# A change to a kernel

A Trainium2 kernel in raw Bass. Each change is traced through the code before it is run; then its result is given, and at the end why.

## The inputs

From the reference program:

~~~python
kernel_name = 'mk_xattn_ffn_d1_seqx_r8_26cd4e'
~~~

The reference program's inputs, by name, type and shape:

~~~text
x: float32 [8, 128, 128]
ctx_1024: float32 [8, 77, 128]
L0_xattn_wq: float32 [128, 128]
L0_xattn_wk: float32 [128, 128]
L0_xattn_wv: float32 [128, 128]
L0_xattn_wproj: float32 [128, 128]
L0_ffn_gate_w: float32 [32, 128]
L0_ffn_gate_bias: float32 [32]
L0_ffn_expert_gate: float32 [32, 64, 128]
L0_ffn_expert_up: float32 [32, 64, 128]
L0_ffn_expert_down: float32 [32, 128, 64]
L0_ffn_shared_gate: float32 [128, 128]
L0_ffn_shared_up: float32 [128, 128]
L0_ffn_shared_down: float32 [128, 128]
~~~

## The kernel

This version passes the check below. Parts that the changes do not touch are left out, as marked.

~~~python
from contextlib import ExitStack
import concourse.bass as bass
from concourse import mybir
ALU = mybir.AluOpType
ACT = mybir.ActivationFunctionType
AX = mybir.AxisListType
F32 = mybir.dt.float32
I32 = mybir.dt.int32
BF16 = mybir.dt.bfloat16
F16 = mybir.dt.float16
P = 128
D = 128
B, S, SKV = 8, 128, 77
NH, HD = 16, 8
HALVES = 2
BH = B // HALVES * NH
TOK = B // HALVES * S
KV = B // HALVES * SKV
RR = S // NH
RL = TOK // P
C = D // HD
NKEY = SKV * C
CH = 4
# ... lines 24 to 30 stand in the diff
PAIRS = NE // 2
UNITS = PAIRS + 1
# ... lines 33 to 46 stand in the diff
    with ExitStack() as ctx:
        def sb(name, shape, dt=F32):
            return ctx.enter_context(nc.sbuf_tensor(name, shape, dt))
        def sem(name):
            return ctx.enter_context(nc.semaphore(name))
        x_sb = sb("x_sb", [P, HALVES, RL, D])
        ctx_sb = sb("ctx_sb", [P, HALVES, KV])
        wat = sb("wat", [P, 4, D])
        gw = sb("gw", [P, NE])
        gb = sb("gb", [P, NE])
        egu = sb("egu", [P, 2, UNITS, P])
        eds = sb("eds", [P, UNITS, P])
        VS = eds[0:B * HD].rearrange("p u m -> p (u m)")[:, 0:NKEY].rearrange("p (c n) -> p c n", c=C)
        cf = sb("cf", [P, P + NG * NG])
        cb = sb("cb", [P, P + CH * SKV], BF16)
        ch = sb("ch", [P, P], F16)
        sel = sb("sel", [3 * NE, PAIRS, P], BF16)
        identf = cf[:, 0:P]
# ... lines 65 to 77 stand in the diff
        lnv = sb("lnv", [P, HALVES * RL])
        lni = sb("lni", [P, HALVES * RL], I32)
        lny = sb("lny", [P, HALVES * RL])
        lnt = sb("lnt", [P, HALVES * RL])
        xn = sb("xn", [P, HALVES * RL, D])
        xn2 = xn[:, :, :].rearrange("p (f r) d -> p f r d", f=HALVES)
        y = xn2
        xnT = sb("xnT", [P, HALVES, TOK])
        xn2T = xnT
# ... lines 87 to 99 stand in the diff
        mx = sb("mx", [P, BUF, CB * CH])
        Ph = sb("Ph", [P, BUF, CB, CH, SKV], F16)
        Pl = sb("Pl", [P, BUF, CB, CH, SKV], F16)
        PT = sb("PT", [SKV, 2, 2, CB * CH * P], F16)
        osum = sb("osum", [P, 2, CB * CH, HD])
        oden = sb("oden", [P, 2, CB * CH])
        On = QT[:, :].rearrange("p f a n -> p (f a n)").bitcast(F32)[:, 0:HALVES * HD * BH]\
            .rearrange("p (f e n) -> p f e n", f=HALVES, e=HD)
        CT = sb("CT", [P, HALVES, RR, BH])
        x1 = sb("x1", [P, HALVES, RL, D])
        bias12 = sb("bias12", [P, 1])
        ge = sb("ge", [P, RL, NE])
        gs = sb("gs", [P, RL, NE])
        gsc = sb("gsc", [P, RL, NE])
        th = sb("th", [P, 6, RL * NG * 4])
        grp = sb("grp", [P, RL, NG])
        cmp = sb("cmp", [P, 3, RL, NG, NG])
        gcnt = sb("gcnt", [P, RL, NG])
        msk = sb("msk", [P, RL, NE])
        top8 = sb("top8", [P, RL, 8])
        repl = sb("repl", [P, RL, NE])
        wgt = sb("wgt", [P, RL, NE])
        wsum = sb("wsum", [P, RL])
        w3 = sb("w3", [P, RL, 3, NE], BF16)
        wres = sb("wres", [P, RL, NE])
        W3T = sb("W3T", [3 * NE, HALVES, TOK], BF16)
        flat = egu[:, :, :, :].rearrange("p k u m -> p (k u m)")
        sg, h1, hw = (flat[:, 2 * TOK * i:2 * TOK * (i + 1)].rearrange("p (b n) -> p b n", b=2) for i in range(3))
        yT = flat[:, 6 * TOK:7 * TOK]
# ... lines 129 to 141 stand in the diff
        wfac_ready = sem("wfac_ready")
        whigh_ready = sem("whigh_ready")
        wlow_ready = sem("wlow_ready")
        xn_ready = sem("xn_ready")
        xnT_psum = sem("xnT_psum")
        xnT_ready = sem("xnT_ready")
        k_psum = sem("k_psum")
        v_psum = sem("v_psum")
        q_psum = sem("q_psum")
# ... lines 151 to 161 stand in the diff
        k_ordered = sem("k_ordered")
        v_ordered = sem("v_ordered")
        vT_psum = sem("vT_psum")
        v_split = sem("v_split")
# ... lines 166 to 174 left out
        proj_psum = sem("proj_psum")
        xn2_ready = sem("xn2_ready")
        xn2T_psum = sem("xn2T_psum")
        xn2T_ready = sem("xn2T_ready")
        xlow_ready = sem("xlow_ready")
# ... lines 180 to 185 left out
        u_psum = sem("u_psum")
        wb_psum = sem("wb_psum")
        silu_ready = sem("silu_ready")
        h_ready = sem("h_ready")
        down_done = sem("down_done")
        yT_ready = sem("yT_ready")
        y_psum = sem("y_psum")
        y_ready = sem("y_ready")
        s_out = sem("s_out")
# ... lines 195 to 221 stand in the diff
                sp.wait_ge(q_dram, 16 * (hf + 1))
                sp.dma_start(QS[:, hf].rearrange("p c n -> p (c n)"),
# ... lines 224 to 233 stand in the diff
            sp.wait_ge(v_ordered, 1)
            sp.dma_start(eds[:, :, :], ed).then_inc(s_ed, 16)
            for hf in range(HALVES):
                sp.wait_ge(o_ready, CHUNKS * (hf + 1))
                sp.dma_start(od[hf].rearrange("c r e n -> (c r) e n"), On[:, hf]).then_inc(o_dram, 16)
                sp.wait_ge(o_dram, 16 * (hf + 1))
                sp.dma_start(CT[:, hf], od[hf].rearrange("c r e n -> e c r n")).then_inc(c_spread[hf], 16)
            for hf in range(HALVES):
                sp.wait_ge(y_ready, hf + 1)
                for rh in range(2):
                    sp.dma_start(token_view(out, hf, rh), y[64 * rh:64 * rh + 64, hf]).then_inc(s_out, 16)
            sp.wait_ge(s_out, 16 * 2 * HALVES)
        @block.gpsimd
        def _(pool):
# ... lines 248 to 283 stand in the diff
                if t >= BUF:
                    act.wait_ge(pT_psum, t - BUF + 1)
                    act.wait_ge(low_ready, t - BUF + 1)
                b = t % BUF
# ... lines 288 to 297 stand in the diff
                    act.wait_ge(xn2T_psum, hf + 1)
                    nc.scalar.copy(xn2T[:, hf], ps[:, MISC, :])
                    nc.scalar.mul(xh[:, hf], ps[:, MISC, :], XSCALE).then_inc(xn2T_ready, 1)
                if at == step["logits"]:
                    act.wait_ge(logits_psum, hf + 1)
                    if hf:
                        act.wait_ge(w3_ready, hf)
                    nc.scalar.activation(ge[:, :, :], ps[:, MISC, 0:RL * NE].rearrange("p (r e) -> p r e", e=NE),
                                         ACT.Exp, scale=-1.0).then_inc(gexp_ready, 1)
                if at == step.get("w3", NT):
                    act.wait_ge(w3T_psum, hf + 1)
# ... lines 309 to 321 stand in the diff
                if t + 1 < NT:
                    exps(t + 1)
                act.wait_ge(pT_psum, t + 1)
# ... lines 325 to 332 stand in the diff
                for u in range(UNITS):
                    n = hf * UNITS + u
                    act.wait_ge(g_psum, n + 1)
                    if n >= 2:
                        act.wait_ge(h_ready, n - 1)
                    nc.scalar.activation(sg[:, n % 2], ps[:, n % 2, :], ACT.Silu, scale=winv[:, 0:1]).then_inc(silu_ready, 1)
                    if hf == 0:
                        post(1, u)
                act.wait_ge(down_done, UNITS * (hf + 1))
                nc.scalar.copy(yT[:, :], ps[:, 6, :]).then_inc(yT_ready, 1)
        @block.vector
        def _(v):
            steps = [0]
            def link(ins):
# ... lines 347 to 368 stand in the diff
                link(nc.vector.tensor_copy(hi, src))
                link(nc.vector.tensor_tensor(tmp, src, hi, ALU.subtract))
                link(nc.vector.tensor_copy(mid, tmp))
# ... lines 372 to 378 stand in the diff
            def values_split(bank):
                src = ps[0:SKV, 4 + bank, :].rearrange("p (h b e) -> p h b e", h=NH // 2, b=B)
                part = [VV[:, :].rearrange("p (b h) k -> p h b k", h=NH)[:, NH // 2 * bank:NH // 2 * (bank + 1), :, HD * k:HD * (k + 1)]
                        for k in range(3)]
                tmp = res[0:SKV, 0:TOK].rearrange("p (h b e) -> p h b e", h=NH // 2, b=B)
                split3(part[0], part[1], part[2], src, tmp).then_inc(v_split, 1)
                v.wait_ge(v_split, bank + 1)
# ... lines 386 to 392 stand in the diff
                if t >= BUF:
                    v.wait_ge(exps_ready, t - BUF + 1)
                sc = ps[:, 2 * (t % 2):2 * (t % 2) + 2, 0:CH * SKV].rearrange("p g (i j) -> p g i j", j=SKV)
                m = mx[:, t % BUF].rearrange("p (g i) -> p g i", g=CB)
                link(nc.vector.tensor_reduce(m, sc, axis=AX.X, op=ALU.max))
                nc.vector.tensor_tensor(Sm[:, t % BUF], sc, m.unsqueeze(3).broadcast_to([P, CB, CH, SKV]),
                                        ALU.subtract).then_inc(scores_used, 1)
            def evacuate(t):
# ... lines 401 to 403 left out
                nc.vector.tensor_copy(PT[:, t % 2, 1, :].bitcast(F32), ps[0:SKV, 5, :]).then_inc(pT_low, 1)
            def divide(t):
# ... lines 406 to 414 left out
                nc.vector.tensor_tensor(On[:, hf, :, n * k:n * (k + 1)].rearrange("p e i -> p i e"), s,
                                        d.unsqueeze(2).broadcast_to([P, n, HD]), ALU.mult).then_inc(o_ready, 1)
            def weight_factors():
                v.wait_ge(wall_ready, 1)
                link(nc.vector.tensor_scalar(wpow[:, :], wall[:, :], 2.0 ** -60, None, ALU.max))
                link(nc.vector.tensor_scalar(wpow[:, :].bitcast(I32), wpow[:, :].bitcast(I32), 0x7F800000, None,
                                             ALU.bitwise_and))
                nc.vector.tensor_scalar(winv[:, :], wpow[:, :], 1.0 / (WSCALE * XSCALE), None, ALU.mult)
                link(nc.vector.reciprocal(wfac[:, :], wpow[:, :]))
# ... lines 424 to 432 stand in the diff
                k = 0
                while n >= 1:
                    a, b = hi[:, :, 0:n], hi[:, :, n:2 * n]
                    nh = th[:, 2 * (k % 2), 0:RL * NG * n].rearrange("p (q n) -> p q n", n=n)
                    nl = th[:, 2 * (k % 2) + 1, 0:RL * NG * n].rearrange("p (q n) -> p q n", n=n)
                    tl = th[:, 4, 0:RL * NG * n].rearrange("p (q n) -> p q n", n=n)
# ... lines 439 to 560 stand in the diff
        @block.tensor
        def _(pe):
            mm = nc.tensor.matmul
            pe.wait_ge(s_ctx, 32)
            for hf in range(HALVES):
                i = mm(ps[:, 4 + hf, 0:KV], wat[:, 2], ctx_sb[:, hf], start=True, stop=True)
            i.then_inc(v_psum, 1)
            for hf in range(HALVES):
# ... lines 569 to 580 stand in the diff
                pe.wait_ge(v_ordered, 1)
                for h in range(NH):
                    i = nc.tensor.transpose(ps[0:SKV, 4 + h // 8, 64 * (h % 8):64 * (h % 8) + 64],
                                            VR[:, SKV * h:SKV * (h + 1)], identf[0:B * HD, 0:B * HD])
                i.then_inc(vT_psum, 1)
            def scores(t):
                hf, k = t // CHUNKS, t % CHUNKS
                if t >= 2:
# ... lines 589 to 595 stand in the diff
                    for i in range(CH):
                        n = CH * (CB * k + g) + i
                        h = n % NH
                        last = mm(ps[:, bank, SKV * i:SKV * (i + 1)], QS[:, hf, :, n],
                                  KR[:, hf * (B // HALVES) + n // NH, SKV * h:SKV * (h + 1)], start=False, stop=(i == CH - 1))
# ... lines 601 to 606 stand in the diff
                for part, src in ((0, Ph), (1, Pl)):
                    for q in range(CB * CH):
                        last = nc.tensor.transpose(ps[0:SKV, 4 + part, 64 * q:64 * (q + 1)].bitcast(F16),
                                                   src[:, t % BUF, q // CH, q % CH, :], ch[:, :])
                last.then_inc(pT_psum, 1)
            def weigh(t):
                hf, k = t // CHUNKS, t % CHUNKS
                pe.wait_ge(pT_high, t + 1)
# ... lines 615 to 620 stand in the diff
                                  VV[:, CB * CH * t + q, :], start=(part == 0), stop=(part == 1))
                last.then_inc(pv_ready, 1)
            def post(hf, at):
                step = POST[hf]
                if at == step["proj"]:
                    pe.wait_ge(c_spread[hf], 16)
                    for r in range(RL):
                        last = mm(ps[:, MISC, P * r:P * (r + 1)],
                                  CT[:, hf, 2 * r:2 * r + 2, :].rearrange("p r n -> p (r n)"), wat[:, 3],
                                  start=True, stop=True)
                    last.then_inc(proj_psum, 1)
                if at == step["turn"]:
                    pe.wait_ge(xn2_ready, hf + 1)
                    for r in range(RL):
                        last = nc.tensor.transpose(ps[:, MISC, P * r:P * (r + 1)], xn2[:, hf, r], identf)
                    last.then_inc(xn2T_psum, 1)
                if at == step["logits"]:
                    pe.wait_ge(s_gw, 48)
                    pe.wait_ge(xlow_ready, hf + 1)
                    for r in range(RL):
                        last = mm(ps[:, MISC, NE * r:NE * (r + 1)], xn2T[:, hf, P * r:P * (r + 1)], gw[:, :],
                                  start=True, stop=True)
                    last.then_inc(logits_psum, 1)
                if at == step.get("w3", NT):
                    pe.wait_ge(w3_ready, hf + 1)
                    for r in range(RL):
# ... lines 647 to 656 stand in the diff
                if t + 2 < NT:
                    scores(t + 2)
                turn(t)
                if t >= 1:
                    weigh(t - 1)
                post(0, t)
# ... lines 663 to 669 stand in the diff
                hf, u = n // UNITS, n % UNITS
                if u == 0 and hf:
                    pe.wait_ge(w3T_ready, 2)
                for k, ready in ((0, g_psum), (1, u_psum)):
                    if n >= 2:
                        pe.wait_ge(h_ready if k else silu_ready, n - 1)
                    w, wlo = wh[:, k, P * u:P * (u + 1)], wl[:, k, P * u:P * (u + 1)]
# ... lines 677 to 679 left out
                    mm(o, wlo, xh[:, hf], start=False, stop=True).then_inc(ready, 1)
                if u < PAIRS:
                    mm(ps[:, 4 + n % 2, :], sel[:, u], W3T[:, hf], start=True, stop=True).then_inc(wb_psum, 1)
            def down(n):
# ... lines 684 to 687 left out
                mm(ps[:, 6, :], eds[:, u], hw[:, n % 2], start=(u == 0), stop=(u == UNITS - 1)).then_inc(down_done, 1)
# ... lines 689 to 702 left out
def kernel(x, ctx_1024, L0_xattn_wq, L0_xattn_wk, L0_xattn_wv, L0_xattn_wproj, L0_ffn_gate_w, L0_ffn_gate_bias,
# ... lines 704 to 721 left out
    eg = rows(L0_ffn_expert_gate, L0_ffn_shared_gate)
    eu = rows(L0_ffn_expert_up, L0_ffn_shared_up)
# ... lines 724 to 731 left out
    low = np.tril(np.ones((NG, NG)), -1).reshape(1, -1).repeat(P, 0)
# ... lines 733 to 744 left out
~~~

## The check

Each version is built for the chip and then run in the instruction-level simulator with its race detector on. The run must end, and the outputs must be finite and agree with the reference within bounds. A version can fail by a data race, a semaphore race, a deadlock, NaN or inf, wrong values, a read of memory that it has not written, or a refusal by the build. The simulator fills memory that was never written with NaN and refuses most reads of bytes that still belong to an earlier tile.

## Change 1, to the kernel above

~~~diff
--- before.py
+++ after.py
@@ -24,7 +24,7 @@
 CB = 2
 CHUNKS = BH // (CH * CB)
 NT = HALVES * CHUNKS
-BUF = 4
+BUF = 3
 NE = 32
 NG = 4
 TOPK = 8
@@ -33,14 +33,14 @@
 ROUTED_SCALING = 2.5
 EPS = 1e-5
 XSCALE = 4096.0
-WSCALE = 8192.0
+WSCALE = 16384.0
 SCALE = float(HD) ** -0.5
 LN4096 = 8.317766166719343
 PARTS = 3
 ROWS = PARTS * PARTS * HD
 VC = 3 * HD + 1
 def block_kernel(nc, x, ctxT, wattn, gwT, gbias, eg, eu, ed, cf32, cbf16, cf16, csel, out):
-    kd = nc.dram_tensor("kd", (PARTS, HD, C, HALVES * KV), BF16).ap()
+    kd = nc.dram_tensor("kd", (HALVES, PARTS, HD, C, KV), BF16).ap()
     vd = nc.dram_tensor("vd", (B, HD, C, SKV), F32).ap()
     qd = nc.dram_tensor("qd", (HALVES, PARTS, HD, C, TOK), BF16).ap()
     od = nc.dram_tensor("od", (HALVES, C, RR, HD, BH), F32).ap()
@@ -65,13 +65,14 @@
         lower = cf[:, P:P + NG * NG]
         identb = cb[:, 0:P]
         maskneg = cb[:, P:P + CH * SKV]
-        wmax = sb("wmax", [P, 2])
         wall = sb("wall", [P, 2])
         wpow = sb("wpow", [P, 2])
         wfac = sb("wfac", [P, 2])
         winv = sb("winv", [P, 2])
         wh = sb("wh", [P, 2, UNITS * P], F16)
         wl = sb("wl", [P, 2, UNITS * P], F16)
+        wmax = sb("wmax", [P, 2])
+        wabs = wl[:, :, :].rearrange("p k n -> p (k n)").bitcast(F32)
         wsc = egu[:, :, :, :].rearrange("p k u m -> p k (u m)")
         stats = sb("stats", [P, HALVES * RL, 6])
         mv = sb("mv", [P, HALVES * RL, 2])
@@ -87,13 +88,14 @@
         xh = sb("xh", [P, HALVES, TOK], F16)
         xl = sb("xl", [P, HALVES, TOK], F16)
         QT = sb("QT", [P, HALVES, PARTS, TOK], BF16)
-        KT = sb("KT", [P, PARTS, HALVES * KV], BF16)
+        KT = sb("KT", [P, HALVES, PARTS, KV], BF16)
         VT = sb("VT", [P, HALVES * KV])
         res = sb("res", [P, HALVES * KV])
         QS = sb("QS", [ROWS, HALVES, C * RR, BH], BF16)
-        early = sb("early", [P, 2, BUF, CB, CH, SKV])
-        Sm, P32 = early[:, 0], early[:, 1]
-        KS = early[0:ROWS].rearrange("p a b g i j -> p (a b g i j)").bitcast(BF16).rearrange("p (c n) -> p c n", c=C)
+        KS = sb("KS", [P, HALVES, C, KV], BF16)
+        P32 = KS[:, 0].rearrange("p c n -> p (c n)").bitcast(F32)[:, 0:BUF * CB * CH * SKV]\
+            .rearrange("p (b g i j) -> p b g i j", b=BUF, g=CB, i=CH)
+        Sm = sb("Sm", [P, BUF, CB, CH, SKV])
         KR = sb("KR", [ROWS, B, NKEY], BF16)
         VR = sb("VR", [B * HD, NKEY])
         VV = sb("VV", [SKV, B * NH, VC], BF16)
@@ -129,13 +131,14 @@
         ps = ctx.enter_context(nc.psum_tensor("ps", [P, 8, 512], F32))
         MISC = 7
         s_cf = sem("s_cf")
-        s_x = sem("s_x")
+        s_x = [sem(f"s_x{i}") for i in range(HALVES)]
         s_ctx = sem("s_ctx")
         s_gw = sem("s_gw")
         s_egu = sem("s_egu")
         s_ed = sem("s_ed")
         s_cb = sem("s_cb")
         consts_set = sem("consts_set")
+        k1_ordered = sem("k1_ordered")
         dve = sem("dve")
         wmax_ready = sem("wmax_ready")
         wall_ready = sem("wall_ready")
@@ -151,11 +154,11 @@
         k_split = sem("k_split")
         v_copied = sem("v_copied")
         q_split = sem("q_split")
-        k_dram = sem("k_dram")
+        k_dram = [sem(f"k_dram{i}") for i in range(HALVES)]
         v_dram = sem("v_dram")
         q_dram = sem("q_dram")
         o_dram = sem("o_dram")
-        k_spread = sem("k_spread")
+        k_spread = [sem(f"k_spread{i}") for i in range(HALVES)]
         v_spread = sem("v_spread")
         q_spread = [sem(f"q_spread{i}") for i in range(HALVES)]
         c_spread = [sem(f"c_spread{i}") for i in range(HALVES)]
@@ -195,27 +198,34 @@
         def token_view(t, hf, rh):
             v = t.rearrange("(f n) s d -> f (n s) d", f=HALVES)[hf]
             return v.rearrange("(a h l) d -> h a l d", h=2, l=RL)[rh]
+        W0, WN = 5, 8
+        PER_OP, PER_OP1 = 4, 6
         POST = {0: dict(spread=9, proj=11, norm=11, turn=12, low=13, logits=13, gate=14),
-                1: dict(spread=1, proj=3, norm=3, turn=5, low=6, logits=6, gate=7, w3=11)}
+                1: dict(spread=1, proj=3, norm=3, turn=7, low=8, logits=8, gate=9, w3=14)}
         block = ctx.enter_context(nc.Block())
         @block.sync
         def _(sp):
             for hf in range(HALVES):
                 for rh in range(2):
-                    sp.dma_start(x_sb[64 * rh:64 * rh + 64, hf], token_view(x, hf, rh)).then_inc(s_x, 16)
+                    sp.dma_start(x_sb[64 * rh:64 * rh + 64, hf], token_view(x, hf, rh)).then_inc(s_x[hf], 16)
             sp.dma_start(ctx_sb[:, :, :], ctxT).then_inc(s_ctx, 16)
             sp.dma_start(wat[:, :, :], wattn).then_inc(s_ctx, 16)
             sp.dma_start(cf[:, :], cf32).then_inc(s_cf, 16)
+            for k, src in ((0, eg), (1, eu)):
+                sp.dma_start(egu[:, k], src).then_inc(s_egu, 16)
             sp.wait_ge(v_copied, 1)
             sp.dma_start(vd.rearrange("b e c n -> (e c) b n"), VT[:, :]).then_inc(v_dram, 16)
             sp.wait_ge(k_split, 1)
-            sp.dma_start(kd.rearrange("a e c n -> (e c) a n"), KT[:, :, :]).then_inc(k_dram, 16)
+            for hf in range(HALVES):
+                sp.dma_start(kd[hf].rearrange("a e c n -> (e c) a n"), KT[:, hf]).then_inc(k_dram[hf], 16)
             sp.wait_ge(v_dram, 16)
             sp.dma_start(VS, vd.rearrange("b e c n -> (b e) c n")).then_inc(v_spread, 16)
-            sp.wait_ge(k_dram, 16)
-            for i in range(PARTS):
-                sp.dma_start(KS[PARTS * HD * i:PARTS * HD * (i + 1)].rearrange("p c n -> p (c n)"),
-                             kd.rearrange("a e c n -> e a (c n)")).then_inc(k_spread, 16)
+            def spread_keys(hf):
+                sp.wait_ge(k_dram[hf], 16)
+                for i in range(PARTS):
+                    sp.dma_start(KS[PARTS * HD * i:PARTS * HD * (i + 1), hf].rearrange("p c n -> p (c n)"),
+                                 kd[hf].rearrange("a e c n -> e a (c n)")).then_inc(k_spread[hf], 16)
+            spread_keys(0)
             for hf in range(HALVES):
                 sp.wait_ge(q_split, hf + 1)
                 sp.dma_start(qd[hf].rearrange("a e c n -> (e c) a n"), QT[:, hf]).then_inc(q_dram, 16)
@@ -224,10 +234,9 @@
                              qd[hf].rearrange("a e c n -> (a e) (c n)").unsqueeze(1)
                              .broadcast_to([PARTS * HD, PARTS, C * TOK])).then_inc(q_spread[hf], 16)
                 if hf == 0:
+                    spread_keys(1)
                     sp.dma_start(cb[:, :], cbf16).then_inc(s_cb, 16)
                     sp.dma_start(ch[:, :], cf16).then_inc(s_cb, 16)
-            for k, src in ((0, eg), (1, eu)):
-                sp.dma_start(egu[:, k], src).then_inc(s_egu, 16)
             sp.dma_start(gw[:, :], gwT).then_inc(s_gw, 16)
             sp.dma_start(gb[:, :], gbias.partition_broadcast(P)).then_inc(s_gw, 16)
             sp.dma_start(sel[:, :, :], csel).then_inc(s_gw, 16)
@@ -248,36 +257,42 @@
             nc.gpsimd.memset(bias12[:, :], LN4096).then_inc(consts_set, 1)
             pool.wait_ge(consts_set, 1)
             nc.gpsimd.memset(VV[:, :, VC - 1:VC], 1.0).then_inc(consts_set, 1)
+            pool.wait_ge(wmax_ready, 2)
+            nc.gpsimd.partition_all_reduce(wall[:, :], wmax[:, :], P, bass.bass_isa.ReduceOp.max).then_inc(wall_ready, 1)
+            pool.wait_ge(wall_ready, 1)
+            pool.wait_ge(k_spread[1], 16 * PARTS)
+            done = 0
             for t in range(NT):
                 pool.wait_ge(exps_ready, t + 1)
-                if t == 0:
-                    pool.wait_ge(consts_set, 2)
-                else:
+                if t:
                     pool.wait_ge(low_ready, t)
                 if t >= BUF:
                     pool.wait_ge(pT_psum, t - BUF + 1)
                 nc.gpsimd.tensor_tensor(Pl[:, t % BUF], P32[:, t % BUF], Ph[:, t % BUF], ALU.subtract)\
                     .then_inc(low_ready, 1)
-                if t == 2:
-                    pool.wait_ge(wmax_ready, 1)
+                if t < 6:
+                    b, a = 4 + t // 3, 26 * (t % 3)
+                    e = min(a + 26, SKV)
                     pool.wait_ge(low_ready, t + 1)
-                    nc.gpsimd.partition_all_reduce(wall[:, :], wmax[:, :], P, bass.bass_isa.ReduceOp.max)\
-                        .then_inc(wall_ready, 1)
-                    pool.wait_ge(wall_ready, 1)
-                if 5 <= t < 5 + 2 * 5:
-                    k, f = (t - 5) // 5, (t - 5) % 5
-                    a, b = f * UNITS * P // 5, min((f + 1) * UNITS * P // 5, UNITS * P)
-                    pool.wait_ge(whigh_ready, k + 1)
+                    nc.gpsimd.tensor_copy(KR[:, b, C * a:C * e].rearrange("p (r c) -> p r c", c=C),
+                                          KS[0:ROWS, 1, :, SKV * (b - 4) + a:SKV * (b - 4) + e].rearrange("p c r -> p r c"))\
+                        .then_inc(k1_ordered, 1)
+                    pool.wait_ge(k1_ordered, t + 1)
+                if W0 + 1 <= t < W0 + 1 + WN:
+                    f = t - W0 - 1
+                    a, b = f * UNITS * P // WN, (f + 1) * UNITS * P // WN
+                    pool.wait_ge(whigh_ready, f + 1)
                     pool.wait_ge(low_ready, t + 1)
-                    nc.gpsimd.tensor_tensor(wl[:, k, a:b], wsc[:, k, a:b], wh[:, k, a:b], ALU.subtract)\
+                    nc.gpsimd.tensor_tensor(wl[:, :, a:b], wsc[:, :, a:b], wh[:, :, a:b], ALU.subtract)\
                         .then_inc(wlow_ready, 1)
-                    pool.wait_ge(wlow_ready, t - 4)
+                    pool.wait_ge(wlow_ready, f + 1)
         @block.scalar
         def _(act):
             def key_order(batches):
                 for b in batches:
+                    n = SKV * (b % 4)
                     i = nc.scalar.copy(KR[:, b].rearrange("p (r c) -> p r c", c=C),
-                                       KS[:, :, SKV * b:SKV * (b + 1)].rearrange("p c r -> p r c"))
+                                       KS[0:ROWS, b // 4, :, n:n + SKV].rearrange("p c r -> p r c"))
                 i.then_inc(k_ordered, 1)
             def exps(t):
                 act.wait_ge(scores_used, t + 1)
@@ -288,10 +303,12 @@
                 nc.scalar.activation(Ph[:, b], Sm[:, b], ACT.Exp, bias=bias12[:, 0:1], scale=SCALE)
                 nc.scalar.activation(P32[:, b], Sm[:, b], ACT.Exp, bias=bias12[:, 0:1], scale=SCALE)\
                     .then_inc(exps_ready, 1)
-            def weights_high(k):
-                act.wait_ge(wfac_ready, 1)
-                nc.scalar.activation(wh[:, k, :], wsc[:, k, :], ACT.Copy, scale=wfac[:, k:k + 1])
-                nc.scalar.activation(wsc[:, k, :], wsc[:, k, :], ACT.Copy, scale=wfac[:, k:k + 1]).then_inc(whigh_ready, 1)
+            def weights_high(f):
+                a, b = f * UNITS * P // WN, (f + 1) * UNITS * P // WN
+                for k in range(2):
+                    nc.scalar.activation(wh[:, k, a:b], wsc[:, k, a:b], ACT.Copy, scale=wfac[:, k:k + 1])
+                    i = nc.scalar.activation(wsc[:, k, a:b], wsc[:, k, a:b], ACT.Copy, scale=wfac[:, k:k + 1])
+                i.then_inc(whigh_ready, 1)
             def post(hf, at):
                 step = POST[hf]
                 if at == step["turn"]:
@@ -309,13 +326,20 @@
                     nc.scalar.copy(W3T[:, hf], ps[0:3 * NE, MISC, 0:TOK // 2].bitcast(BF16)).then_inc(w3T_ready, 1)
             act.wait_ge(v_psum, 1)
             nc.scalar.copy(VT[:, :].rearrange("p (f n) -> p f n", f=HALVES), ps[:, 4:6, 0:KV]).then_inc(v_copied, 1)
-            for hf in range(HALVES):
+            def rows_turned(hf):
                 act.wait_ge(xnT_psum, hf + 1)
-                nc.scalar.copy(xnT[:, hf], ps[:, hf, :]).then_inc(xnT_ready, 1)
+                nc.scalar.copy(xnT[:, hf], ps[:, 3 * hf, :]).then_inc(xnT_ready, 1)
+            rows_turned(0)
+            act.wait_ge(s_egu, 32)
+            for k in range(2):
+                if k:
+                    act.wait_ge(wmax_ready, k)
+                nc.scalar.activation(wabs, wsc[:, k], ACT.Abs, accum_out=wmax[:, k:k + 1]).then_inc(wmax_ready, 1)
             act.wait_ge(v_spread, 16)
             nc.scalar.copy(VR[:, :].rearrange("p (r c) -> p r c", c=C), VS.rearrange("p c r -> p r c")).then_inc(v_ordered, 1)
-            act.wait_ge(k_spread, 16 * PARTS)
-            key_order(range(1, B, 2))
+            act.wait_ge(k_spread[0], 16 * PARTS)
+            key_order([2, 3])
+            rows_turned(1)
             act.wait_ge(consts_set, 1)
             exps(0)
             for t in range(NT):
@@ -325,8 +349,13 @@
                 if t >= 2:
                     act.wait_ge(pv_ready, t - 1)
                 nc.scalar.copy(PT[:, t % 2, 0, :].bitcast(F32), ps[0:SKV, 4, :]).then_inc(pT_high, 1)
-                if t in (3, 5):
-                    weights_high((t - 3) // 2)
+                if t in (0, 2):
+                    act.wait_ge(k_spread[1], 16 * PARTS)
+                    key_order([6 + t // 2])
+                if t == W0:
+                    act.wait_ge(wfac_ready, 1)
+                if W0 <= t < W0 + WN:
+                    weights_high(t - W0)
                 post(0, t)
             post(0, NT)
             for hf in range(HALVES):
@@ -347,22 +376,29 @@
                 steps[0] += 1
                 ins.then_inc(dve, 1)
                 v.wait_ge(dve, steps[0])
+            def after(ins):
+                steps[0] += 1
+                n = steps[0]
+                ins.then_inc(dve, 1)
+                yield
+                v.wait_ge(dve, n)
             def row_stats(tiles):
                 n = len(tiles)
                 for r in range(n):
                     i = nc.vector.bn_stats(stats[:, r], tiles[r])
-                link(i)
+                    if r % 2:
+                        yield from after(i)
                 for r in range(n):
                     i = nc.vector.bn_aggr(mv[:, r], stats[:, r])
-                link(i)
+                yield from after(i)
                 var, guess, y, t = lnv[:, 0:n], lni[:, 0:n], lny[:, 0:n], lnt[:, 0:n]
-                link(nc.vector.tensor_scalar(var, mv[:, 0:n, 1], EPS, None, ALU.add))
-                link(nc.vector.tensor_scalar(guess, var.bitcast(I32), 1, None, ALU.logical_shift_right))
-                link(nc.vector.tensor_scalar(y.bitcast(I32), guess, -1.0, 1597463007.0, ALU.mult, ALU.add))
+                yield from after(nc.vector.tensor_scalar(var, mv[:, 0:n, 1], EPS, None, ALU.add))
+                yield from after(nc.vector.tensor_scalar(guess, var.bitcast(I32), 1, None, ALU.logical_shift_right))
+                yield from after(nc.vector.tensor_scalar(y.bitcast(I32), guess, -1.0, 1597463007.0, ALU.mult, ALU.add))
                 for _ in range(3):
-                    link(nc.vector.tensor_tensor(t, y, y, ALU.mult))
-                    link(nc.vector.scalar_tensor_tensor(out=t, in0=t, scalar=-0.5, in1=var, op0=ALU.mult, op1=ALU.mult))
-                    link(nc.vector.scalar_tensor_tensor(out=y, in0=t, scalar=1.5, in1=y, op0=ALU.add, op1=ALU.mult))
+                    yield from after(nc.vector.tensor_tensor(t, y, y, ALU.mult))
+                    yield from after(nc.vector.scalar_tensor_tensor(out=t, in0=t, scalar=-0.5, in1=var, op0=ALU.mult, op1=ALU.mult))
+                    yield from after(nc.vector.scalar_tensor_tensor(out=y, in0=t, scalar=1.5, in1=y, op0=ALU.add, op1=ALU.mult))
             def normalise_row(dst, src, r):
                 return nc.vector.tensor_scalar(dst, src, mv[:, r, 0:1], lny[:, r:r + 1], ALU.subtract, ALU.mult)
             def split3(hi, mid, lo, src, tmp):
@@ -372,7 +408,7 @@
                 return nc.vector.tensor_tensor(lo, tmp, mid, ALU.subtract)
             def keys_split():
                 v.wait_ge(k_psum, 1)
-                part = [KT[:, k].rearrange("p (f n) -> p f n", f=HALVES) for k in range(3)]
+                part = [KT[:, :, k] for k in range(3)]
                 tmp = res[:, 0:HALVES * KV].rearrange("p (f n) -> p f n", f=HALVES)
                 split3(part[0], part[1], part[2], ps[:, 2:4, 0:KV], tmp).then_inc(k_split, 1)
                 v.wait_ge(k_split, 1)
@@ -386,7 +422,7 @@
             def key_order(batches):
                 for b in batches:
                     i = nc.vector.tensor_copy(KR[:, b].rearrange("p (r c) -> p r c", c=C),
-                                              KS[:, :, SKV * b:SKV * (b + 1)].rearrange("p c r -> p r c"))
+                                              KS[0:ROWS, 0, :, SKV * b:SKV * (b + 1)].rearrange("p c r -> p r c"))
                 i.then_inc(k_ordered, 1)
             def shift(t):
                 v.wait_ge(scores_ready, t + 1)
@@ -424,9 +460,9 @@
                 nc.vector.tensor_scalar(wfac[:, :], wfac[:, :], WSCALE, None, ALU.mult).then_inc(wfac_ready, 1)
             def gate_scores(hf):
                 v.wait_ge(gexp_ready, hf + 1)
-                link(nc.vector.tensor_scalar(ge[:, :, :], ge[:, :, :], 1.0, None, ALU.add))
-                link(nc.vector.reciprocal(gs[:, :, :], ge[:, :, :]))
-                link(nc.vector.tensor_tensor(gsc[:, :, :], gs[:, :, :], gb[:, :].unsqueeze(1).broadcast_to([P, RL, NE]), ALU.add))
+                yield from after(nc.vector.tensor_scalar(ge[:, :, :], ge[:, :, :], 1.0, None, ALU.add))
+                yield from after(nc.vector.reciprocal(gs[:, :, :], ge[:, :, :]))
+                yield from after(nc.vector.tensor_tensor(gsc[:, :, :], gs[:, :, :], gb[:, :].unsqueeze(1).broadcast_to([P, RL, NE]), ALU.add))
                 hi = gsc[:, :, :].rearrange("p r (g k) -> p (r g) k", g=NG)
                 lo = None
                 n = NE // NG // 2
@@ -439,122 +475,138 @@
                     tm = th[:, 5, 0:RL * NG * n].rearrange("p (q n) -> p q n", n=n)
                     nc.vector.tensor_tensor(nh, a, b, ALU.max)
                     if lo is None:
-                        link(nc.vector.tensor_tensor(nl, a, b, ALU.min))
+                        yield from after(nc.vector.tensor_tensor(nl, a, b, ALU.min))
                     else:
                         nc.vector.tensor_tensor(tl, a, b, ALU.min)
-                        link(nc.vector.tensor_tensor(tm, lo[:, :, 0:n], lo[:, :, n:2 * n], ALU.max))
-                        link(nc.vector.tensor_tensor(nl, tl, tm, ALU.max))
+                        yield from after(nc.vector.tensor_tensor(tm, lo[:, :, 0:n], lo[:, :, n:2 * n], ALU.max))
+                        yield from after(nc.vector.tensor_tensor(nl, tl, tm, ALU.max))
                     hi, lo = nh, nl
                     n //= 2
                     k += 1
                 g3 = grp[:, :, :]
-                link(nc.vector.tensor_tensor(g3, hi.rearrange("p (r g) n -> p r (g n)", r=RL),
+                yield from after(nc.vector.tensor_tensor(g3, hi.rearrange("p (r g) n -> p r (g n)", r=RL),
                                              lo.rearrange("p (r g) n -> p r (g n)", r=RL), ALU.add))
             def gate_weights(hf):
                 g3 = grp[:, :, :]
                 other = g3.unsqueeze(2).broadcast_to([P, RL, NG, NG])
                 own = g3.unsqueeze(3).broadcast_to([P, RL, NG, NG])
                 nc.vector.tensor_tensor(cmp[:, 0], other, own, ALU.is_gt)
-                link(nc.vector.tensor_tensor(cmp[:, 1], other, own, ALU.is_equal))
+                yield from after(nc.vector.tensor_tensor(cmp[:, 1], other, own, ALU.is_equal))
                 low4 = lower.rearrange("p (i j) -> p i j", i=NG).unsqueeze(1).broadcast_to([P, RL, NG, NG])
-                link(nc.vector.tensor_tensor(cmp[:, 1], cmp[:, 1], low4, ALU.mult))
-                link(nc.vector.tensor_tensor(cmp[:, 2], cmp[:, 0], cmp[:, 1], ALU.add))
-                link(nc.vector.tensor_reduce(gcnt[:, :, :], cmp[:, 2], axis=AX.X, op=ALU.add))
-                link(nc.vector.tensor_scalar(gcnt[:, :, :], gcnt[:, :, :], 1.5, None, ALU.is_lt))
-                link(nc.vector.tensor_tensor(msk[:, :, :].rearrange("p r (g k) -> p r g k", g=NG),
+                yield from after(nc.vector.tensor_tensor(cmp[:, 1], cmp[:, 1], low4, ALU.mult))
+                yield from after(nc.vector.tensor_tensor(cmp[:, 2], cmp[:, 0], cmp[:, 1], ALU.add))
+                yield from after(nc.vector.tensor_reduce(gcnt[:, :, :], cmp[:, 2], axis=AX.X, op=ALU.add))
+                yield from after(nc.vector.tensor_scalar(gcnt[:, :, :], gcnt[:, :, :], 1.5, None, ALU.is_lt))
+                yield from after(nc.vector.tensor_tensor(msk[:, :, :].rearrange("p r (g k) -> p r g k", g=NG),
                                              gsc[:, :, :].rearrange("p r (g k) -> p r g k", g=NG),
                                              gcnt[:, :, :].unsqueeze(3).broadcast_to([P, RL, NG, NE // NG]), ALU.mult))
                 for r in range(RL):
                     i = nc.vector.max(top8[:, r], msk[:, r])
-                link(i)
+                yield from after(i)
                 for r in range(RL):
                     i = nc.vector.match_replace(out=repl[:, r], in_to_replace=top8[:, r], in_values=msk[:, r], imm_value=-3.0e38)
-                link(i)
-                link(nc.vector.tensor_tensor(repl[:, :, :], repl[:, :, :], msk[:, :, :], ALU.not_equal))
-                link(nc.vector.tensor_tensor(wgt[:, :, :], gs[:, :, :], repl[:, :, :], ALU.mult))
-                link(nc.vector.tensor_reduce(wsum[:, :], wgt[:, :, :], axis=AX.X, op=ALU.add))
-                link(nc.vector.tensor_scalar(wsum[:, :], wsum[:, :], 1e-20, None, ALU.add))
-                link(nc.vector.reciprocal(wsum[:, :], wsum[:, :]))
-                link(nc.vector.tensor_scalar(wsum[:, :], wsum[:, :], ROUTED_SCALING, None, ALU.mult))
-                link(nc.vector.tensor_tensor(wgt[:, :, :], wgt[:, :, :], wsum[:, :].unsqueeze(2).broadcast_to([P, RL, NE]), ALU.mult))
+                yield from after(i)
+                yield from after(nc.vector.tensor_tensor(repl[:, :, :], repl[:, :, :], msk[:, :, :], ALU.not_equal))
+                yield from after(nc.vector.tensor_tensor(wgt[:, :, :], gs[:, :, :], repl[:, :, :], ALU.mult))
+                yield from after(nc.vector.tensor_reduce(wsum[:, :], wgt[:, :, :], axis=AX.X, op=ALU.add))
+                yield from after(nc.vector.tensor_scalar(wsum[:, :], wsum[:, :], 1e-20, None, ALU.add))
+                yield from after(nc.vector.reciprocal(wsum[:, :], wsum[:, :]))
+                yield from after(nc.vector.tensor_scalar(wsum[:, :], wsum[:, :], ROUTED_SCALING, None, ALU.mult))
+                yield from after(nc.vector.tensor_tensor(wgt[:, :, :], wgt[:, :, :], wsum[:, :].unsqueeze(2).broadcast_to([P, RL, NE]), ALU.mult))
                 if hf:
                     v.wait_ge(w3T_psum, hf)
-                link(nc.vector.tensor_copy(w3[:, :, 0], wgt[:, :, :]))
-                link(nc.vector.tensor_tensor(wres[:, :, :], wgt[:, :, :], w3[:, :, 0], ALU.subtract))
-                link(nc.vector.tensor_copy(w3[:, :, 1], wres[:, :, :]))
+                yield from after(nc.vector.tensor_copy(w3[:, :, 0], wgt[:, :, :]))
+                yield from after(nc.vector.tensor_tensor(wres[:, :, :], wgt[:, :, :], w3[:, :, 0], ALU.subtract))
+                yield from after(nc.vector.tensor_copy(w3[:, :, 1], wres[:, :, :]))
                 nc.vector.tensor_tensor(w3[:, :, 2], wres[:, :, :], w3[:, :, 1], ALU.subtract).then_inc(w3_ready, 1)
-            def post(hf, at):
-                step = POST[hf]
-                if at == step["norm"]:
-                    v.wait_ge(proj_psum, hf + 1)
-                    link(nc.vector.tensor_tensor(x1[:, hf].rearrange("p l d -> p (l d)"),
-                                                 x_sb[:, hf].rearrange("p l d -> p (l d)"), ps[:, MISC, :], ALU.add))
-                    row_stats([x1[:, hf, r] for r in range(RL)])
-                    for r in range(RL):
-                        i = normalise_row(xn2[:, hf, r], x1[:, hf, r], r)
-                    i.then_inc(xn2_ready, 1)
-                    v.wait_ge(xn2_ready, hf + 1)
-                if at == step["low"]:
-                    v.wait_ge(xn2T_ready, hf + 1)
-                    nc.vector.scalar_tensor_tensor(out=xl[:, hf], in0=ps[:, MISC, :], scalar=XSCALE, in1=xh[:, hf],
-                                                   op0=ALU.mult, op1=ALU.subtract).then_inc(xlow_ready, 1)
-                if at == step["gate"]:
-                    gate_scores(hf)
-                if at == step["gate"] + 1:
-                    gate_weights(hf)
-            v.wait_ge(s_x, 64)
-            row_stats([x_sb[:, hf, r] for hf in range(HALVES) for r in range(RL)])
-            for hf in range(HALVES):
+            def post(hf):
+                v.wait_ge(proj_psum, hf + 1)
+                yield from after(nc.vector.tensor_tensor(x1[:, hf].rearrange("p l d -> p (l d)"),
+                                                         x_sb[:, hf].rearrange("p l d -> p (l d)"), ps[:, MISC, :], ALU.add))
+                yield from row_stats([x1[:, hf, r] for r in range(RL)])
                 for r in range(RL):
-                    i = normalise_row(xn[:, RL * hf + r], x_sb[:, hf, r], RL * hf + r)
+                    i = normalise_row(xn2[:, hf, r], x1[:, hf, r], r)
+                    if r < RL - 1:
+                        yield
+                i.then_inc(xn2_ready, 1)
+                yield
+                v.wait_ge(xn2_ready, hf + 1)
+                v.wait_ge(xn2T_ready, hf + 1)
+                nc.vector.scalar_tensor_tensor(out=xl[:, hf], in0=ps[:, MISC, :], scalar=XSCALE, in1=xh[:, hf],
+                                               op0=ALU.mult, op1=ALU.subtract).then_inc(xlow_ready, 1)
+                yield
+                yield from gate_scores(hf)
+                yield from gate_weights(hf)
+            def all_of(stage):
+                for _ in stage:
+                    pass
+            def some_of(stage, n):
+                for _ in range(n):
+                    next(stage, None)
+            def rows_norm(hf):
+                v.wait_ge(s_x[hf], 32)
+                all_of(row_stats([x_sb[:, hf, r] for r in range(RL)]))
+                for r in range(RL):
+                    i = normalise_row(xn[:, RL * hf + r], x_sb[:, hf, r], r)
                 i.then_inc(xn_ready, 1)
-            keys_split()
-            for hf in range(HALVES):
+                v.wait_ge(xn_ready, hf + 1)
+            def queries_split(hf):
                 v.wait_ge(q_psum, hf + 1)
                 split3(QT[:, hf, 0], QT[:, hf, 1], QT[:, hf, 2], ps[:, 6 + hf, :], res[:, 0:TOK]).then_inc(q_split, 1)
                 v.wait_ge(q_split, hf + 1)
-            v.wait_ge(vT_psum, 1)
-            for bank in range(2):
-                values_split(bank)
-            v.wait_ge(k_spread, 16 * PARTS)
-            key_order(range(0, B, 2))
-            v.wait_ge(k_ordered, 2)
-            v.wait_ge(q_dram, 32)
+            rows_norm(0)
+            keys_split()
+            queries_split(0)
+            rows_norm(1)
+            v.wait_ge(k_spread[0], 16 * PARTS)
+            key_order([0, 1])
             shift(0)
             shift(1)
-            v.wait_ge(s_egu, 32)
-            nc.vector.tensor_reduce(wmax[:, :], egu[:, :, :, :].rearrange("p k u m -> p k (u m)"), axis=AX.X, op=ALU.max,
-                                    apply_absolute_value=True).then_inc(wmax_ready, 1)
+            v.wait_ge(vT_psum, 1)
+            values_split(0)
+            values_split(1)
+            queries_split(1)
+            v.wait_ge(q_dram, 32)
+            stage = post(0)
             for t in range(NT):
+                n = PER_OP if t >= POST[0]["norm"] else 0
                 if t >= 2:
                     divide(t - 2)
+                    some_of(stage, n)
                 if t + 2 < NT:
                     shift(t + 2)
+                    some_of(stage, n)
                 evacuate(t)
-                if t == 3:
+                some_of(stage, n)
+                if t == 2:
                     weight_factors()
-                post(0, t)
             divide(NT - 2)
+            some_of(stage, PER_OP)
             divide(NT - 1)
-            post(0, NT)
-            v.wait_ge(wfac_ready, 1)
+            all_of(stage)
+            stage = post(1)
             for hf in range(HALVES):
                 for u in range(UNITS):
-                    n = hf * UNITS + u
-                    v.wait_ge(silu_ready, n + 1)
-                    v.wait_ge(u_psum, n + 1)
-                    if n >= 2:
-                        v.wait_ge(down_done, n - 1)
+                    m = hf * UNITS + u
+                    n = PER_OP1 if hf == 0 and u >= POST[1]["norm"] else 0
+                    v.wait_ge(silu_ready, m + 1)
+                    v.wait_ge(u_psum, m + 1)
+                    if m >= 2:
+                        v.wait_ge(down_done, m - 1)
                     up_dst = h1 if u < PAIRS else hw
-                    i = nc.vector.scalar_tensor_tensor(out=up_dst[:, n % 2], in0=ps[:, 2 + n % 2, :], scalar=winv[:, 1:2],
-                                                       in1=sg[:, n % 2], op0=ALU.mult, op1=ALU.mult)
+                    i = nc.vector.scalar_tensor_tensor(out=up_dst[:, m % 2], in0=ps[:, 2 + m % 2, :], scalar=winv[:, 1:2],
+                                                       in1=sg[:, m % 2], op0=ALU.mult, op1=ALU.mult)
                     if u < PAIRS:
-                        link(i)
+                        part = after(i)
+                        next(part)
+                        some_of(stage, min(n, 1))
+                        next(part, None)
                         v.wait_ge(wb_psum, hf * PAIRS + u + 1)
-                        i = nc.vector.tensor_tensor(hw[:, n % 2], h1[:, n % 2], ps[:, 4 + n % 2, :], ALU.mult)
+                        i = nc.vector.tensor_tensor(hw[:, m % 2], h1[:, m % 2], ps[:, 4 + m % 2, :], ALU.mult)
                     i.then_inc(h_ready, 1)
-                    if hf == 0:
-                        post(1, u)
+                    some_of(stage, n)
+                if hf == 0:
+                    all_of(stage)
                 v.wait_ge(y_psum, hf + 1)
                 nc.vector.tensor_tensor(y[:, hf].rearrange("p l d -> p (l d)"),
                                         x1[:, hf].rearrange("p l d -> p (l d)"), ps[:, MISC, :], ALU.add).then_inc(y_ready, 1)
@@ -569,12 +621,13 @@
                 i = mm(ps[:, 2 + hf, 0:KV], wat[:, 1], ctx_sb[:, hf], start=True, stop=True)
             i.then_inc(k_psum, 1)
             pe.wait_ge(s_cf, 16)
-            for hf in range(HALVES):
+            def queries(hf):
                 pe.wait_ge(xn_ready, hf + 1)
+                if hf:
+                    pe.wait_ge(k_split, 1)
                 for r in range(RL):
-                    i = nc.tensor.transpose(ps[:, hf, P * r:P * (r + 1)], xn[:, RL * hf + r], identf)
+                    i = nc.tensor.transpose(ps[:, 3 * hf, P * r:P * (r + 1)], xn[:, RL * hf + r], identf)
                 i.then_inc(xnT_psum, 1)
-            for hf in range(HALVES):
                 pe.wait_ge(xnT_ready, hf + 1)
                 mm(ps[:, 6 + hf, :], wat[:, 0], xnT[:, hf], start=True, stop=True).then_inc(q_psum, 1)
             def values():
@@ -589,7 +642,9 @@
                     pe.wait_ge(scores_used, t - 1)
                 if k == 0:
                     pe.wait_ge(q_spread[hf], 16)
-                    pe.wait_ge(k_ordered, 2)
+                    pe.wait_ge(k_ordered, 2 + 2 * hf)
+                    if hf:
+                        pe.wait_ge(k1_ordered, 6)
                 for g in range(CB):
                     bank = 2 * (t % 2) + g
                     mm(ps[:, bank, 0:CH * SKV], identb, maskneg, start=True, stop=False)
@@ -601,6 +656,8 @@
                 last.then_inc(scores_ready, 1)
             def turn(t):
                 pe.wait_ge(low_ready, t + 1)
+                if t == 0:
+                    pe.wait_ge(v_split, 2)
                 if t >= 1:
                     pe.wait_ge(pT_high, t)
                     pe.wait_ge(pT_low, t)
@@ -615,6 +672,8 @@
                 pe.wait_ge(pT_low, t + 1)
                 if t >= 1:
                     pe.wait_ge(o_ready, t)
+                else:
+                    pe.wait_ge(q_split, 1)
                 for q in range(CB * CH):
                     for part in range(2):
                         last = mm(ps[:, 6, 32 * q:32 * q + VC], PT[:, t % 2, part, P * q:P * (q + 1)],
@@ -647,10 +706,10 @@
                         last = nc.tensor.transpose(ps[0:3 * NE, MISC, 64 * r:64 * (r + 1)].bitcast(BF16),
                                                    w3[:, r].rearrange("p a e -> p (a e)"), identb)
                     last.then_inc(w3T_psum, 1)
+            queries(0)
             values()
+            queries(1)
             pe.wait_ge(s_cb, 32)
-            pe.wait_ge(v_split, 2)
-            pe.wait_ge(q_split, 2)
             for t in range(2):
                 scores(t)
             for t in range(NT):
@@ -663,7 +722,7 @@
             weigh(NT - 1)
             post(0, NT)
             pe.wait_ge(s_ed, 16)
-            pe.wait_ge(wlow_ready, 10)
+            pe.wait_ge(wlow_ready, WN)
             pe.wait_ge(w3T_ready, 1)
             pe.wait_ge(o_ready, NT)
             def up(n):
~~~

### Trace

1. The diff, in order:
 - BUF 4→3 (Sm, P32, Ph, Pl, mx); WSCALE 8192→16384; kd gets a leading half.
 - wmax moves; wabs is a new fp32 view over wl. KT is split by half; KS becomes its own [P, HALVES, C, KV]; P32 lies over KS[:, 0]; Sm stands alone.
 - s_x, k_dram, k_spread become lists; k1_ordered is new. PER_OP, PER_OP1 = 4, 6; POST[1] moves later.
 - SP: egu loads early; keys spread by half.
 - Pool: all-reduce before the loop, consts_set 2 wait gone, batches 4 and 5 ordered, wl in eight slices.
 - ACT: Abs with accum_out gives wmax; batches 2, 3, 6, 7; weights_high in slices.
 - DVE: link becomes the generator step after(); post becomes a stage advanced by some_of.
 - PE: queries(hf) uses banks 0 and 3; the k_ordered wait becomes 2 + 2·hf, and the v_split and q_split waits move.

2. Constants: TOK = 4·128 = 512, RL = 4, BH = 64, CHUNKS = 8, NT = 16, KV = 308, NE = 32, PAIRS = 16, UNITS = 17.

3. Does P32 overwrite keys still to be read? KS[:, 0] holds 16·308 bf16 = 2464 fp32; P32 takes 3·2·4·77 = 1848. exps(0) waits scores_used 1, which DVE posts in shift(0) after its key_order([0, 1]); ACT's own key_order([2, 3]) is covered by the same wait, since shift(0) waits for scores(0), which waits for k_ordered 2. Half 1 is outside the view. Closed.

4. Is wabs the right size? wl is 2·2176 fp16 = 2176 fp32, equal to wsc[:, k]. Pool writes wl only after whigh_ready from ACT. The Trainium skill states that the activation accumulator adds along the free dimension, so wmax is a sum of magnitudes. A sum is at least the maximum, so scaled weights stay below 2·16384 = 32768, within fp16, and winv uses the same wpow and WSCALE. The low fp16 part absorbs the smaller values. Values hold.

5. Key ordering for half 1: Pool t = 0..5 gives b = 4, 4, 4, 5, 5, 5 with a = 0, 26, 52 and e = 26, 52, 77; ACT does 6 and 7 at t = 0 and 2. scores(8), at PE t = 6, waits k_ordered 4 and k1_ordered 6. Can the wait for 2 be met by other increments? ACT's second one follows pT_psum 1, which follows that wait. Closed.

6. PSUM reuse: bank 3 transposes wait k_split 1; scores(1) follows xnT_ready 2; turn(0) waits v_split 2 for banks 4 and 5; weigh(0) waits q_split 1 for bank 6. Bank 7 goes to proj only after c_spread[0], which SP issues after q_split 2. Closed.

7. VV's ones: Pool no longer waits for consts_set 2. Its later wall_ready wait and low_ready increments follow the memset on Pool, and PE reads VV only behind pT_psum. The Trainium skill warns that the Pool cores are not a barrier to one another between instructions, but it makes an instruction's completion cover all eight cores. This is a weaker point, not a clear fault.

8. wl slices: f = t − 6, t = 6..13, 272 columns each; whigh_ready f + 1 is posted at ACT t = f + 5. PE waits wlow_ready 8. Closed.

9. Now the stage. Question: does some_of make DVE block on something that needs DVE's own later work? Count the yields of post(0), one per next():
 - 1: x1 add, after proj_psum.
 - 2, 3: bn_stats, yielding at r = 1 and r = 3.
 - 4: bn_aggr. 5, 6, 7: var, guess, y. 8 to 16: three rounds of three.
 - 17, 18, 19: normalise r = 0, 1, 2. 20: r = 3 with xn2_ready, then yield.
 - 21: waits xn2_ready and xn2T_ready, writes xl with xlow_ready, yields.
 - 22: enters gate_scores: "v.wait_ge(gexp_ready, hf + 1)".

10. Run the DVE loop with n = 4 from t = 11 (POST[0]["norm"]):
 - t = 11: divide(9), nexts 1–4; shift(13), 5–8; evacuate(11), 9–12.
 - t = 12: divide(10), 13–16; shift(14), 17–20; evacuate(12), 21–24.
 So nexts 21 and 22 both fall at the end of t = 12, before divide(11), which opens t = 13.

11. Next 1 at t = 11: proj_psum comes from PE post(0, 11) after weigh(10), which needs o_ready 10, reached by divide(9). Satisfied. Next 21: PE post(0, 12) turn follows weigh(11), needing o_ready 11, given by divide(10); xn2_ready came at next 20; ACT at t = 12 copies and posts xn2T_ready. Satisfied.

12. Next 22 needs gexp_ready 1. ACT posts it at POST[0]["logits"] = 13 after logits_psum 1. PE posts that in post(0, 13), and PE's iteration is scores(15), turn(13), weigh(12), post(0, 13). weigh(12) holds "pe.wait_ge(o_ready, t)" with t = 12. o_ready gains one per divide (SP's CHUNKS·(hf+1) agrees), so after divide(10) it is 11. The twelfth is divide(11), at DVE t = 13.

13. The cycle: DVE at t = 12 waits for gexp_ready 1; ACT for logits_psum 1; PE at weigh(12) for o_ready 12; that increment stands behind DVE's wait on the same in-order queue. Does another path raise any of these? gexp_ready has one producer, logits_psum one, o_ready only divide. In the old code gate_scores ran at post(0, 14), after divide(12), so this order is new. The waits are fixed by program order, not timing.

14. In the later part, post(1) at six per operation would start at u = 3 with its own stages; the run does not reach it.

15. Weighing: the Pool memset order is doubtful only, while the cycle in step 13 occurs on every schedule. Steps 3–6 leave no earlier failure. The left-out opening lines of divide cannot move its increment earlier than its call. The forecast is a hang at the end of DVE's t = 12.

Verdict before the run: it deadlocks (chance of passing: 4 in 100).

### Result

The version deadlocked.

~~~text
DeadlockException: Deadlock detected!
simulate(): machine quiescent with 41 timeline(s) still parked — deadlock:
  core 0 I-2064: parked on SemWait { wait: SyncWait { sync_type: semaphore, id: 149, ant_name: Some("o_ready"), wait_mode: sem_ge_imm, wait_value: Some(12), wait_reg: None }, receive_overhead_ns: 29 }
  core 0 I-223: parked on SemWait 
~~~

## Trying a fix

Step 13 found it: parked I-2064, `o_ready` at least 12, is `weigh(12)`; the second entry is cut. Step 22 of the stage must follow `divide(11)`, step 20 precede `shift(15)`: `PER_OP` 3 does both. `post(1)` likely slips alike: its wait steps need units 4, 8, 8.

~~~diff
--- before.py
+++ after.py
@@ -200,5 +200,5 @@
             return v.rearrange("(a h l) d -> h a l d", h=2, l=RL)[rh]
         W0, WN = 5, 8
-        PER_OP, PER_OP1 = 4, 6
+        PER_OP, PER_OP1 = 3, 4
         POST = {0: dict(spread=9, proj=11, norm=11, turn=12, low=13, logits=13, gate=14),
                 1: dict(spread=1, proj=3, norm=3, turn=7, low=8, logits=8, gate=9, w3=14)}
@@ -589,5 +589,5 @@
                 for u in range(UNITS):
                     m = hf * UNITS + u
-                    n = PER_OP1 if hf == 0 and u >= POST[1]["norm"] else 0
+                    n = PER_OP1 if hf == 0 and u > POST[1]["norm"] else 0
                     v.wait_ge(silu_ready, m + 1)
                     v.wait_ge(u_psum, m + 1)
~~~

At three per operation, steps 19 to 21 follow `divide(11)` and step 22 follows `shift(15)`, when `o_ready` is 12. In `post(1)`, five steps per unit from `u` = 4 put step 20 at the end of unit 7, 21 inside unit 8, 22 after its `h_ready`, and 49 in unit 13, before `w3` at 14. The tensor engine's unit loop is left out, so its order is likely only; races or values in the unrun tail remain a risk. Chance of passing: 82 in 100.

The patched version passed the check.

The run confirms that three steps per operation cure the cycle, on the simulator only and not on a chip. The patch spreads less of the stage over the loop than four steps per operation would: seven of the 49 steps of `post(0)` are left to `all_of(stage)` after `divide(NT - 1)`. The `post(1)` pacing leans on the left-out PE loop, and no run tested it alone. "need units 4, 8, 8" is not shown: those are places that work, and nothing shows that they are the earliest ones.

## Why change 1 failed

A wait must not precede, on its own queue, an instruction that its producer needs. An engine's wait holds back what stands after it in that engine's own program, so such an instruction is never issued. Before the change `gate_scores` ran at `post(0, 14)`, after `divide(12)`; the stage counts operations and knows nothing of step numbers.

The cycle follows from program order, so a chip would hang too (not run); the Trainium skill's page on debugging hangs lists unsatisfiable semaphore waits as a cause.

The trace in hindsight. The forecast was right, and by the real cause. Steps 10, 12 and 13 decided it, and they hold: the count of the generator's yields placed the blocking wait one trip too early.

Step 15 leans on the left-out opening of `divide`, but only for the place of an increment that is printed. Step 7 left the order of Pool's VV memset as a doubt; the patched version does not touch those lines and passed the check, which settles nothing about a chip. Step 14 left the pacing of `post(1)` untraced, and the failing run did not reach it; the patched version ran through it, with the pacing altered.

To carry over. When a fixed sequence is turned into a generator advanced a set number of steps per loop trip, count the steps to each cross-engine wait, and check that everything its producer needs from the same queue is issued before that wait. The loop's own waits need the same check: a step of the generator that their producer needs must come before them, as step 20 must come before `shift(15)`.
